# A change to a kernel

A Trainium2 kernel in raw Bass. Each change is traced through the code before it is run; then its result is given, and at the end why.

## The inputs

The reference program's inputs, by name, type and shape:

~~~text
x: float32 [1, 512, 512]
ctx_1024: float32 [1, 8192, 512]
itok_BxS_0_4095: int32 [1, 512]
itok_BxS2_1_4095: int32 [1, 8192]
L0_xattn_W_q: float32 [512, 512]
L0_xattn_b_q: float32 [512]
L0_xattn_W_kv: float32 [512, 1024]
L0_xattn_b_kv: float32 [1024]
L0_xattn_W_o: float32 [512, 512]
L0_xattn_b_o: float32 [512]
L0_attn_w_qkv: float32 [512, 1536]
L0_attn_w_o: float32 [512, 512]
L0_attn_log_scale: float32 [16]
L0_ffn_router_w: float32 [32, 512]
L0_ffn_router_bias: float32 [32]
L0_ffn_gate_w: float32 [32, 128, 512]
L0_ffn_up_w: float32 [32, 128, 512]
L0_ffn_down_w: float32 [32, 512, 128]
L0_ffn_sgate_w: float32 [512, 512]
L0_ffn_sup_w: float32 [512, 512]
L0_ffn_sdown_w: float32 [512, 512]
~~~

## The kernel

This version passes the check below. Parts that the changes do not touch are left out, as marked.

~~~python
import math
from contextlib import ExitStack
import concourse.bass as bass
# ... lines 4 to 9 stand in the diff
AX = mybir.AxisListType.X
T = 512
D = 512
NCH = 16
NE = 36
# ... lines 15 to 71 left out
VALUES_END = queue_
def on_pe(kt):
    return kt % 8 == 7
def sums_done(z):
    g, kt = z // 64, z % 64
# ... lines 77 to 88 stand in the diff
    with ExitStack() as top:
        program(nc, A, out, top)
def program(nc, A, out, top):
    def sem(name):
        return top.enter_context(nc.semaphore(name))
# ... lines 94 to 98 left out
    def load(queue, to, of):
        to, of = (a.bitcast(F32) if a.dtype == F32R else a for a in (to, of))
        return queue.dma_start(to, of)
    pe, act, dve, pool, sp = nc.tensor, nc.scalar, nc.vector, nc.gpsimd, nc.sync
    kscr = nc.dram_tensor("kscr", (4, NCH, 2, 128, 512), F32, kind="Internal").ap()
# ... lines 104 to 111 stand in the diff
    cst = sbp("cst", [128, 48])
    ones = sbp("ones", [128, 32])
    X = sbp("X", [128, 4, 512])
    st6 = sbp("st6", [128, 4, 6])
    mv = sbp("mv", [128, 4, 2])
# ... lines 117 to 294 left out
    def first_act():
        for h in range(2):
            load(act, posi[8:9, h * 512:(h + 1) * 512], A["pos_q"]).then_inc(pos_in, 16)
        load(act, posi[0:8, :], A["pos_k"].rearrange("o (b n) -> (o b) n", b=8)).then_inc(pos_in, 16)
        load(act, cosv[0:9, 0:256], A["c_sel"]).then_inc(pos_in, 16)
# ... lines 300 to 302 left out
        act.copy(yh[0][:, :, :], y[:, :, :]).then_inc(yh_done, 1)
        act.wait_ge(wk_in, 16)
        act.copy(Wh[:, :, 0:512], wk[:, :, :]).then_inc(w_high, 1)
        act.wait_ge(wv_in, 16)
        act.copy(Wh[:, :, 512:1024], wv[:, :, :]).then_inc(w_high, 1)
        for n, (c, u) in enumerate(UNITS):
# ... lines 309 to 313 left out
            if n == 8:
                for g in range(4):
                    act.wait_ge(q_proj, g + 1)
                    act.activation(qe[:, g, :], PS[:, (4, 5, 0, 1)[g], :], ACT.Identity,
                                   bias=cst[:, 8 + g:9 + g]).then_inc(q_out_ps, 1)
                    if g == 0:
                        act.activation(sinq, sinv[:, 1024:1536], ACT.Copy, scale=cst[:, 20:21]).then_inc(tables, 1)
# ... lines 321 to 323 left out
            if u < 4:
                if u == 0 and c > 1:
                    act.wait_ge(kl_done, c - 1)
                act.activation(kr[c % 2][:, u, :], PS[:, 6 + n % 2, :], ACT.Identity,
                               bias=cst[:, 12 + u:13 + u]).then_inc(kv_taken, 1)
# ... lines 329 to 338 left out
    def first_act_side(slot):
# ... lines 340 to 349 left out
        if slot == LAYER_NORM:
# ... lines 351 to 353 left out
            act.copy(wqh[:, :, :], wq[:, :, :]).then_inc(w_high, 1)
# ... lines 355 to 366 left out
        if slot in KEY_HIGH:
# ... lines 368 to 375 left out
            act.copy(khd[c % 2][:, g, 0:512], kr[c % 2][:, g, :]).then_inc(kh_done, 1)
        if slot in QUERY_HIGH:
            g = QUERY_HIGH[slot]
            act.wait_ge(q_turned, 4 * g + 4)
            act.copy(qh[:, g, :], qe[:, g, :]).then_inc(qh_done, 1)
        if slot in Y_HIGH:
# ... lines 382 to 386 left out
            act.copy(yh[c % 2][:, k, :], y[:, k, :]).then_inc(yh_done, 1)
        if slot == FIRST_KEYS:
            act.activation(rstd[:, 0:1], epst[:, 0:1], ACT.Exp)
    def act_rows(g):
        act.wait_ge(rows_made, g + 1)
        act.copy(nmT[32 * g:32 * g + 4, :], PS[0:4, 7 if g else 6, :]).then_inc(row_done, 1)
    def first_dve():
# ... lines 394 to 403 left out
        for i in range(3):
            dve.wait_ge(pos_spread, i + 1)
            dve.tensor_scalar(ang[:, i * 512:(i + 1) * 512], PS[:, i, :], cst[:, 0:1], None, ALU.mult).then_inc(angles, 1)
        dve.wait_ge(angles, 3)
        dve.tensor_scalar(nn[:, :], ang[:, :], INV2PI, MAGIC, ALU.mult, ALU.add).then_inc(angles, 1)
# ... lines 409 to 411 left out
        dve.scalar_tensor_tensor(ang[:, :], nn[:, :], -P2A, ang[:, :], ALU.mult, ALU.add).then_inc(angles, 1)
        dve.wait_ge(angles, 6)
        dve.scalar_tensor_tensor(ang[:, :], nn[:, :], -P2B, ang[:, :], ALU.mult, ALU.add).then_inc(angles, 1)
# ... lines 415 to 566 left out
        for j, to in enumerate((Wh, Wl)):
# ... lines 568 to 572 left out
        for row, part in ((0, 0), (32, 0), (64, 1)):
            load(sp, kp[i][row:row + 32, :, :],
                 kscr[g, c, part].rearrange("(h p) n -> p h n", h=4)).then_inc(k_in[i], 16)
    def load_v(n):
        load(sp, vt[n % 3], vscr[n // NCH, n % NCH].rearrange("p (j n) -> p j n", j=4)).then_inc(v_in[n % 3], 16)
    def first_sp():
        load(sp, ident[:, :], A["c_ident"]).then_inc(const_in, 16)
        load(sp, cst[:, :], A["cst"]).then_inc(const_in, 16)
        load_y(0)
        load(sp, wk[:, :, :], wkv_[:, :, 0:512]).then_inc(wk_in, 16)
        load(sp, wv[:, :, :], wkv_[:, :, 512:1024]).then_inc(wv_in, 16)
        load(sp, X[:, :, :], A["x"].rearrange("o (t p) d -> p (o t) d", p=128)).then_inc(x_in, 16)
        load(sp, wq[:, :, :], A["wq"].rearrange("(k p) n -> p k n", p=128)).then_inc(wq_in, 16)
        sp.wait_ge(yl_dve, 1)
        load_y(1)
        for slot in range(SLOTS):
            if slot == COSINES:
                sp.wait_ge(tables, 4)
                for hf in range(2):
                    for s in range(2):
                        for t, src in ((0, cosv), (1, nn if s == 0 else sinv)):
                            load(sp, cscr[:, hf, s, :, t, :], src[:, hf * 512:(hf + 1) * 512]).then_inc(table_out[hf], 16)
                    sp.wait_ge(table_out[hf], 64)
                    load_cs(hf)
            if slot == QUERY_LOW:
                sp.wait_ge(ql_done, 1)
                load(sp, qscr[0], qh[:, :, :]).then_inc(q_out, 16)
                load(sp, qscr[1], ql[:, :, :]).then_inc(q_out, 16)
# ... lines 601 to 612 left out
            if slot in KEY_LOW:
                c = KEY_LOW[slot]
                sp.wait_ge(kh_done, 4 * c + 4)
                load(sp, kscr[:, c, 0].rearrange("g p n -> p g n"), kh[c % 2][:, :, :]).then_inc(kh_out[c % 2], 16)
                sp.wait_ge(kl_done, c + 1)
                load(sp, kscr[:, c, 1].rearrange("g p n -> p g n"), kl[:, :, :]).then_inc(kl_out, 16)
# ... lines 619 to 631 left out
            if slot % 12 == 11 and slot < UNIT_SLOTS and UNITS[slot // 12][1] == 7:
                c = UNITS[slot // 12][0]
                sp.wait_ge(kv_taken, UNIT[c, 7] + 1)
                load(sp, vscr[:, c].rearrange("g p n -> p g n"), vo[:, :, :]).then_inc(v_out, 16)
# ... lines 636 to 653 left out
    O, DEN = PS[:, 6, :], PS[:, 7, :]
# ... lines 655 to 721 left out
    def second_act():
# ... lines 723 to 726 left out
        for p in range(STEPS):
# ... lines 728 to 739 left out
            if p == 17:
                act.wait_ge(rest_in, 48)
                act.copy(R[2][:, :, :], wo_f[:, :, :]).then_inc(wo_high, 1)
# ... lines 743 to 750 left out
    def take_output(g):
# ... lines 752 to 754 left out
        act.copy(on[g % 2][:, :], O).then_inc(o_taken, 1)
    def split_output(g):
        act.wait_ge(o_scaled, 2 * g + 2)
        act.activation(R[0][:, g, :], on[g % 2][:, :], ACT.Identity, bias=cst[:, 16 + g:17 + g]).then_inc(oT_high, 1)
# ... lines 759 to 771 left out
    def add_up(s):
# ... lines 773 to 784 left out
        else:
            dve.wait_ge(summed, 56 * g + nth - 1)
            dve.tensor_tensor(a[:, :, :], a[:, :, :], P[s % 4][:, :, :], ALU.add).then_inc(summed, 1)
    def scale_output(g):
# ... lines 789 to 793 left out
        dve.tensor_tensor(o[:, :], o[:, :], rec[:, :], ALU.mult).then_inc(o_scaled, 1)
    def low_output(g):
        dve.wait_ge(oT_high, g + 1)
        dve.scalar_tensor_tensor(R[1][:, g, :], on[g % 2][:, :], cst[:, 16 + g:17 + g], R[0][:, g, :].bitcast(F32),
                                 ALU.add, ALU.subtract).then_inc(oT_low, 1)
    def second_pool():
# ... lines 800 to 804 left out
        for p in range(STEPS):
# ... lines 806 to 812 left out
            if 128 <= s < 144 and s % 4 == 1:
# ... lines 814 to 816 left out
                pool.tensor_tensor(X[:, t, :], X[:, t, :], bo[:, :], ALU.add).then_inc(x_bias, 1)
# ... lines 818 to 839 left out
    def second_sp():
# ... lines 841 to 845 left out
        load(sp, n2[:, :], A["c_pos"].to_broadcast([128, 512])).then_inc(rest_in, 16)
        load(sp, wo_f[:, :, :], A["wo_x"].rearrange("(k p) n -> p k n", p=128)).then_inc(rest_in, 16)
        load(sp, bo[:, :], A["b_o"].to_broadcast([128, 512])).then_inc(rest_in, 16)
        for p in range(STEPS):
            if p == 2 * 200 + 1:
                sp.wait_ge(den_made, 3)
                for i in range(2):
                    load(sp, W0[i][:, :, :], wqkv[:, :, i * 512:(i + 1) * 512]).then_inc(qw_in, 16)
# ... lines 854 to 864 left out
    wqkv = A["w_qkv"].rearrange("(k p) n -> p k n", p=128)
# ... lines 866 to 872 left out
    last_, sbe = stack()
    first_pair = sbe("first_pair", [128, 3072])
    rounded, sbr = stack()
    ws = [[sbr(f"w{p_}{x_}", [128, 4, 512], F32R) for p_ in "qk"] for x_ in "hl"]
    rounded.close()
    Wp = sbe("Wp", [128, 3, 3072])
    rw = sbe("rw", [128, 4, 32])
    rb = sbe("rb", [128, 32])
# ... lines 881 to 887 stand in the diff
    qk = [sbq(f"qk{i}", [128, 4, 512]) for i in range(2)]
    swp = [sbq(f"swp{i}", [128, 512]) for i in range(2)]
    idr = sbq("idr", [128, 128], F32R)
    mask = sbq("mask", [128, 256])
# ... lines 892 to 894 left out
    recx = sbq("recx", [128, 512])
    rt = [sbq(f"rt{i}", [128, 512]) for i in range(2)]
    P2 = [xT] + [sbq(f"P2{i}", [128, 4, 512]) for i in (1, 2)]
    PT = [sbq(f"PT{j}", [128, 4, 512 - 128 * j]) for j in range(4)]
# ... lines 899 to 905 stand in the diff
    early_high, roots, xT1_high = (sem("early_high"), sem("roots"),
                                                  sem("xT1_high"))
    vw_high, side_act, raised, at_high = sem("vw_high"), sem("side_act"), sem("raised"), sem("at_high")
    wo2_high, xT2_act = sem("wo2_high"), sem("xT2_act")
    o3_done, qw_low, norms, xT1_low, rotated = (sem("o3_done"), sem("qw_low"), sem("norms"), sem("xT1_low"),
# ... lines 911 to 913 left out
    xT2_dve = sem("xT2_dve")
    w_lows = sem("w_lows")
    pair_in = [sem(f"pair_in{i}") for i in range(11)]
    slot_of = [first_pair[:, :], Wp[:, 0, :], Wp[:, 1, :], Wp[:, 2, :],
               cs2[:, :, :, :].rearrange("p a b c -> p (a b c)")[:, 0:3072]]
    def load_pair(n):
        e = 32 + 2 * n if n < 2 else 2 * (n - 2)
        i = SLOT[n]
        load(sp, slot_of[i].rearrange("p (e n) -> p e n", e=2),
             A["w_e"][e:e + 2].rearrange("e p n -> p e n")).then_inc(pair_in[i], 16)
# ... lines 924 to 971 left out
    def turn_input(nth, made, spare):
        for _ in range(18):
            pe.matmul(PS[:, spare, :], R[3][:, 0, 0:128], R[3][:, 0, :], start=True, stop=True)
        for t in range(4):
            pe.wait_ge(norms, 17 * nth + 14 + t)
# ... lines 977 to 1085 left out
    def third_act():
# ... lines 1087 to 1089 left out
        act.activation(cs2[:, 1, :, :], cs2[:, 1, :, :], ACT.Sin, scale=cst[:, 20:21]).then_inc(sincos, 1)
        act.activation(cs2[:, 0, :, :], cs2[:, 0, :, :], ACT.Sin, scale=-1.0, bias=hpi[:, 0:1]).then_inc(sincos, 1)
        act.wait_ge(o3_done, 2)
        act.activation(R[0][:, 3, :], o3[:, :], ACT.Identity, bias=cst[:, 19:20]).then_inc(early_high, 1)
        act.wait_ge(qw_in, 32)
        act.copy(wh[0][:, :, :], W0[0][:, :, :]).then_inc(early_high, 1)
        act.copy(wh[1][:, :, :], W0[1][:, :, :]).then_inc(early_high, 1)
        act.activation(dmy[:, 0:1], epst[:, 0:1], ACT.Sqrt)
        act.wait_ge(norms, 12)
        act.activation(rstd[:, :], mv[:, :, 1], ACT.Sqrt, bias=epst[:, 0:1]).then_inc(roots, 1)
        split_high(xT1_made, xT1_high)
        act.wait_ge(vw_in, 32)
        act.copy(wh[2][:, :, :], at_[:, :, :]).then_inc(vw_high, 1)
        act.copy(idr[:, :], ident[:, :]).then_inc(vw_high, 1)
        act.copy(mkr[:, :], mask[:, 0:128]).then_inc(vw_high, 1)
# ... lines 1105 to 1107 left out
        for u in range(12):
# ... lines 1109 to 1120 left out
            if 2 < u < 7:
# ... lines 1122 to 1124 left out
                act.copy(R[2][:, u - 3, :], W0[0][:, u - 3, :]).then_inc(wo2_high, 1)
# ... lines 1126 to 1129 left out
        act.wait_ge(norms, 17 + 12)
        act.activation(rstd[:, :], mv[:, :, 1], ACT.Sqrt, bias=epst[:, 0:1]).then_inc(roots, 1)
        for t in (0, 2):
            act.wait_ge(xT2_made, t + 1)
            act.copy(xT[:, :, t * 128:(t + 1) * 128],
                     PS[:, 4 + t, :].rearrange("p (c n) -> p c n", c=4)).then_inc(xT2_act, 1)
    def take_projection(part, u):
# ... lines 1137 to 1140 left out
        else:
            act.copy((qk[1] if part == 1 else V2)[:, u, :], PS[:, side_bank(k), :]).then_inc(side_act, 1)
# ... lines 1143 to 1155 left out
    def take_turned(u):
# ... lines 1157 to 1161 left out
        act.copy(turned_to(qt, j), PS[:, side_bank(k), :].rearrange("p (h n) -> p h n", h=4)).then_inc(side_act, 1)
    def take_shares(g):
# ... lines 1164 to 1167 left out
        act.copy(rt[g % 2][:, :], PS[:, side_bank(k), :]).then_inc(side_act, 1)
    def high_attention(g):
        act.wait_ge(at_done, g + 1)
        act.copy(R[0][:, g, :], at_[:, g, :]).then_inc(at_high, 1)
    def norm_input(nth, bank):
        for qt in range(4):
            dve.wait_ge(outs, 4 * nth + qt + 1)
            dve.tensor_tensor(X[:, qt, :], X[:, qt, :], PS[:, bank + qt, :], ALU.add).then_inc(norms, 1)
            dve.wait_ge(norms, 17 * nth + 3 * qt + 1)
            dve.bn_stats(st6[:, qt, :], X[:, qt, :]).then_inc(norms, 1)
            dve.wait_ge(norms, 17 * nth + 3 * qt + 2)
            dve.bn_aggr(mv[:, qt, :], st6[:, qt, :]).then_inc(norms, 1)
        dve.wait_ge(roots, nth + 1)
        dve.reciprocal(rstd[:, :], rstd[:, :]).then_inc(norms, 1)
        dve.wait_ge(norms, 17 * nth + 13)
        for qt in range(4):
            dve.tensor_scalar(xn2[:, qt, :], X[:, qt, :], mv[:, qt, 0:1], rstd[:, qt:qt + 1],
                              ALU.subtract, ALU.mult).then_inc(norms, 1)
# ... lines 1186 to 1191 left out
    def third_dve():
# ... lines 1193 to 1196 left out
        dve.tensor_tensor(o3[:, :], o3[:, :], rec3[:, :], ALU.mult).then_inc(o3_done, 1)
        dve.wait_ge(early_high, 1)
        dve.scalar_tensor_tensor(R[1][:, 3, :], o3[:, :], cst[:, 19:20], R[0][:, 3, :].bitcast(F32),
                                 ALU.add, ALU.subtract).then_inc(o3_done, 1)
# ... lines 1201 to 1225 left out
        for t in (1, 3):
            dve.wait_ge(xT2_made, t + 1)
            dve.tensor_copy(xT[:, :, t * 128:(t + 1) * 128],
                            PS[:, 4 + t, :].rearrange("p (c n) -> p c n", c=4)).then_inc(xT2_dve, 1)
    def rotate(part, g):
# ... lines 1231 to 1239 left out
        dve.tensor_tensor(x, x, cs2[:, 0, g, :], ALU.mult).then_inc(rotated, 1)
        dve.tensor_tensor(z, z, cs2[:, 1, g, :], ALU.mult).then_inc(rotated, 1)
        dve.wait_ge(rotated, n + 3)
        dve.tensor_tensor(x, x, z, ALU.add).then_inc(rotated, 1)
# ... lines 1244 to 1259 left out
    def weighted(g):
# ... lines 1261 to 1266 left out
        dve.tensor_copy(recx[:, :].rearrange("p (h o) -> p h o", o=32),
                        den[:, c].rearrange("p (h o) -> p h o", o=1).to_broadcast([128, 16, 32])).then_inc(shares, 1)
        side_emptied(dve, SIDE["share", g])
        dve.wait_ge(pv2_made, g + 1)
        if g == 0:
            dve.wait_ge(w_lows, 8)
        dve.tensor_tensor(at_[:, g, :], PS[:, 7, :], rt[g % 2][:, :], ALU.mult).then_inc(at_done, 1)
    def low_attention(g):
        dve.wait_ge(at_high, g + 1)
# ... lines 1276 to 1282 stand in the diff
        pool.wait_ge(vw_high, 1)
        for k in range(4):
            pool.tensor_tensor(wl[2][:, k, :], at_[:, k, :], wh[2][:, k, :].bitcast(F32), ALU.subtract).then_inc(w_lows, 1)
        pool.wait_ge(side_made, SIDE["project", 2, 3] + 1)
        for k in range(4):
            pool.wait_ge(wo2_high, k + 1)
            pool.tensor_tensor(R[3][:, k, :], W0[0][:, k, :], R[2][:, k, :].bitcast(F32), ALU.subtract).then_inc(w_lows, 1)
    def third_sp():
        sp.wait_ge(den_made, 4)
        load(sp, at_[:, :, :], wqkv[:, :, 1024:1536]).then_inc(vw_in, 16)
        load(sp, mask[:, :], A["c_mask"]).then_inc(vw_in, 16)
        load(sp, rw[:, :, :], A["router_w"].rearrange("(k p) n -> p k n", p=128)).then_inc(router_in, 16)
        load(sp, rb[:, :], A["router_b"].to_broadcast([128, 32])).then_inc(router_in, 16)
        sp.wait_ge(qw_low, 1)
# ... lines 1297 to 1302 stand in the diff
            load_pair(n)
# ... lines 1304 to 1311 stand in the diff
    third_pool()
    third_sp()
    third.close()
    fourth, sbm = stack()
    lg = sbm("lg", [128, 4, 32])
# ... lines 1317 to 1323 stand in the diff
    over = sbm("over", [128, 4, 32])
    place = sbm("place", [128, 4, 32])
    gap = sbm("gap", [128, 32])
    steps = sbm("steps", [128, 32, 7])
# ... lines 1328 to 1346 stand in the diff
    slot_of += [Wq[:, i, :] for i in range(3)]
    G = plain[:, :].rearrange("p (t j d) -> p t j d", t=4, j=4)
    first_rows, gap_rows, tile_rows, step_rows = rows[:, 0:32], rows[:, 32:64], rows[:, 64:95], rows[:, 95:102]
    def weights(n, b):
        return slot_of[SLOT[n]][:, 1536 * b:1536 * (b + 1)]
    def gate_up(n, b, k):
# ... lines 1353 to 1407 stand in the diff
                                gate_up(n, b, k), start=k == 0, stop=k == 3)
# ... lines 1409 to 1415 stand in the diff
    def pair_down(i):
        n = load_of(i)
        pe.wait_ge(hT_done, i + 1)
        if i > 1:
            pe.wait_ge(o_done, i - 1)
        for b in halves(i):
            ins = pe.matmul(PS[64 * b:64 * b + 64, 2 + i % 2, :], hT[i % 2][:, 64 * b:64 * b + 64],
# ... lines 1423 to 1444 stand in the diff
                turn_tokens(i + 1)
            if i < PAIRS:
                pair_products(i)
            if 0 < i <= PAIRS:
# ... lines 1449 to 1490 stand in the diff
        dve.memset(sel8[:, :, 4:8], 3.0e38).then_inc(choice, 1)
# ... lines 1492 to 1498 stand in the diff
        for t in range(4):
            dve.max(m8[:, t, :], lg[:, t, :]).then_inc(choice, 1)
        dve.wait_ge(choice, 7)
        dve.tensor_copy(sel8[:, :, 0:4], m8[:, :, 0:4]).then_inc(choice, 1)
        dve.wait_ge(choice, 8)
# ... lines 1504 to 1510 stand in the diff
        dve.wait_ge(ranks, 1)
        dve.tensor_tensor(steps[:, :, :], count.rearrange("p (e o) -> p e o", o=1).to_broadcast([128, 32, 7]),
                          step_rows.rearrange("p (o s) -> p o s", o=1).to_broadcast([128, 32, 7]), ALU.is_gt).then_inc(choice, 1)
        dve.scalar_tensor_tensor(place[:, :, :], rank, -1.0, of_tokens(first_rows), ALU.mult, ALU.add).then_inc(choice, 1)
# ... lines 1515 to 1528 stand in the diff
        dve.tensor_tensor(over[:, :, :], over[:, :, :], of_tokens(gap[:, :]), ALU.mult).then_inc(choice, 1)
        dve.wait_ge(choice, 27)
        dve.tensor_tensor(place[:, :, :], place[:, :, :], over[:, :, :], ALU.subtract).then_inc(choice, 1)
        dve.wait_ge(choice, 28)
        for t in range(4):
# ... lines 1534 to 1539 stand in the diff
                          tile_rows.rearrange("p (k o) -> p k o", o=1).to_broadcast([128, 31, 32]), ALU.is_le).then_inc(shares4, 1)
# ... lines 1541 to 1547 stand in the diff
        dve.wait_ge(shares4, 3)
        dve.tensor_tensor(c4, place[:, :, :].rearrange("p t (o e) -> p t o e", o=1).to_broadcast([128, 4, 4, 32]),
                          a8[:, :, 0:4].rearrange("p t (j o) -> p t j o", o=1).to_broadcast([128, 4, 4, 32]),
                          ALU.is_equal).then_inc(shares4, 1)
        dve.reciprocal(total[:, :], total[:, :]).then_inc(shares4, 1)
        dve.wait_ge(shares4, 5)
        dve.tensor_tensor(c4, c4, exps[:, :, :].rearrange("p t (o e) -> p t o e", o=1).to_broadcast([128, 4, 4, 32]),
                          ALU.mult).then_inc(shares4, 1)
        dve.wait_ge(shares4, 6)
        dve.tensor_reduce(wj[:, :, :], c4, AX, ALU.add).then_inc(shares4, 1)
        dve.wait_ge(shares4, 7)
        dve.tensor_tensor(wj[:, :, :], wj[:, :, :], total[:, :].rearrange("p (t o) -> p t o", o=1).to_broadcast([128, 4, 4]),
                          ALU.mult).then_inc(shares4, 1)
        dve.wait_ge(shares4, 8)
        dve.tensor_reduce(wsum[:, :], wj[:, :, :], AX, ALU.add).then_inc(shares4, 1)
        dve.wait_ge(shares4, 9)
        dve.tensor_scalar(wsum[:, :], wsum[:, :], 1e-12, None, ALU.max).then_inc(shares4, 1)
        dve.wait_ge(shares4, 10)
        dve.reciprocal(wsum[:, :], wsum[:, :]).then_inc(shares4, 1)
        dve.wait_ge(shares4, 11)
# ... lines 1568 to 1587 stand in the diff
        shared_hidden(0)
# ... lines 1589 to 1602 stand in the diff
                                  ALU.mult).then_inc(h_made, 1)
            if i:
                z = i - 1
                r = 64 * len(halves(z))
                dve.wait_ge(h_turned, z + 1)
# ... lines 1608 to 1688 stand in the diff
    fourth_pool()
    fourth_sp()
    fourth.close()
    last_.close()
    cross.close()
    base.close()
def kernel(**inputs):
    import numpy as np
# ... lines 1697 to 1699 left out
    I = {k: np.asarray(v) for k, v in inputs.items()}
    f = np.float32
    ar = {}
    ar["x"] = I["x"]
    ar["y"] = np.ascontiguousarray(I["ctx_1024"][0].reshape(NCH, 512, 4, 128).transpose(0, 3, 2, 1)).reshape(NCH, 128, 2048)
    ar["pos_q"] = I["itok_BxS_0_4095"]
    ar["pos_k"] = I["itok_BxS2_1_4095"]
    ar["wo_x"] = I["L0_xattn_W_o"]
    ar["b_o"] = I["L0_xattn_b_o"].reshape(1, 512)
    perm_x = np.arange(512)
    hd_, hf_, pr_ = np.meshgrid(np.arange(4), np.arange(2), np.arange(16), indexing="ij")
    perm = np.concatenate([((4 * g + hd_) * 32 + 2 * pr_ + hf_).ravel() for g in range(4)])
    ar["wq"] = np.ascontiguousarray(I["L0_xattn_W_q"][:, perm_x])
    ar["wkv"] = np.ascontiguousarray(I["L0_xattn_W_kv"][:, np.concatenate([perm_x, 512 + np.arange(512)])])
    cols = np.concatenate([perm, 512 + perm, 1024 + np.arange(512)])
    ar["w_qkv"] = np.ascontiguousarray(I["L0_attn_w_qkv"][:, cols])
    ar["w_o"] = I["L0_attn_w_o"]
    invf = (f(1.0) / np.power(f(10000.0), np.arange(0, 32, 2, dtype=f) / f(32))).astype(f)
    gam = np.array((14.134725142, 21.022039639, 25.01085758, 30.424876126, 32.935061588, 37.586178159, 40.918719012,
                    43.327073281, 48.005150881, 49.773832478, 52.970321478, 56.446247697, 59.347044003, 60.831778525,
                    65.112544048, 67.079810529), dtype=f)
    inv2 = (f(1.0) / (gam / gam[0])).astype(f)
    p = np.arange(128)
    cst = np.zeros((128, 48), f)
    cst[:, 0] = invf[p % 16]
    cst[:, 2] = inv2[p % 16]
    cst[:, 3] = invf[p % 16]
    cst[:, 20] = np.where(p % 32 < 16, -1.0, 1.0)
    cst[:, 21] = p
    for g in range(4):
        cst[:, 4 + g] = I["L0_attn_log_scale"][4 * g + p // 32]
        cst[:, 8 + g] = I["L0_xattn_b_q"][perm_x[128 * g + p]]
        cst[:, 12 + g] = I["L0_xattn_b_kv"][perm_x[128 * g + p]]
        cst[:, 16 + g] = I["L0_xattn_b_kv"][512 + 128 * g + p]
    ar["cst"] = cst
    ar["c_ident"] = np.eye(128, dtype=f)
    sel = np.zeros((9, 256), f)
    sel[p // 16, p] = 1.0
    sel[8, 128:] = 1.0
# ... lines 1739 to 1744 stand in the diff
    ar["c_mask"] = np.concatenate([below, below.T], axis=1)
    ar["router_w"] = np.ascontiguousarray(I["L0_ffn_router_w"].T)
    ar["router_b"] = I["L0_ffn_router_bias"].reshape(1, 32)
    gate = np.concatenate([I["L0_ffn_gate_w"], I["L0_ffn_sgate_w"].reshape(4, 128, 512)])
    up = np.concatenate([I["L0_ffn_up_w"], I["L0_ffn_sup_w"].reshape(4, 128, 512)])
    down = np.concatenate([I["L0_ffn_down_w"].transpose(0, 2, 1),
                           I["L0_ffn_sdown_w"].reshape(512, 4, 128).transpose(1, 2, 0)])
    w_e = np.empty((NE, 128, 1536), f)
    w_e[:, :, 0:512] = gate.reshape(NE, 128, 4, 128).transpose(0, 3, 2, 1).reshape(NE, 128, 512)
    w_e[:, :, 512:1024] = up.reshape(NE, 128, 4, 128).transpose(0, 3, 2, 1).reshape(NE, 128, 512)
    w_e[:, :, 1024:1536] = down
    ar["w_e"] = w_e
    nc = _bacc.Bacc("TRN2", target_bir_lowering=False, num_devices=1, dynamic_dma_scratch_size=2048)
    feed, A = {}, {}
    for name, a in ar.items():
        a = np.ascontiguousarray(a)
        feed["in_" + name] = a
        A[name] = nc.dram_tensor("in_" + name, a.shape, _mybir.dt.from_np(a.dtype), kind="ExternalInput").ap()
    out = nc.dram_tensor("out_0", (1, 512, 512), _mybir.dt.float32, kind="ExternalOutput").ap()
    build(nc, A, out)
    r = _run(nc, [feed], core_ids=[0])
    return r.results[0]["out_0"]
~~~

## The check

Each version is built for the chip and then run in the instruction-level simulator with its race detector on. The run must end, and the outputs must be finite and agree with the reference within bounds. A version can fail by a data race, a semaphore race, a deadlock, NaN or inf, wrong values, a read of memory that it has not written, or a refusal by the build. The simulator fills memory that was never written with NaN and refuses most reads of bytes that still belong to an earlier tile.

## Change 1, to the kernel above

~~~diff
--- before.py
+++ after.py
@@ -4,6 +4,7 @@
 from concourse import mybir
 F32 = mybir.dt.float32
 F32R = mybir.dt.float32r
+BF16 = mybir.dt.bfloat16
 I32 = mybir.dt.int32
 ALU = mybir.AluOpType
 ACT = mybir.ActivationFunctionType
@@ -77,12 +78,16 @@
     return 56 * g + kt - kt // 8 + (not on_pe(kt))
 SLOTS_1 = 2048
 PAIRS = 32
-SLOT = list(range(11)) + [0, 2, 3, 4, 5, 6, 7] + [8, 9, 10, 0, 2, 3, 4, 7, 8, 9, 10, 0, 2, 3, 4, 7]
+NXS = 6
+NO = 4
+SLOT = list(range(11)) + [0, 1, 2, 3, 4, 5, 6] + [7, 8, 9, 10, 0, 1, 2, 3, 4, 7, 8, 9, 10, 0, 1, 2]
 def slot_use(n):
     before = [k for k in range(n) if SLOT[k] == SLOT[n]]
     return len(before), before[-1] if before else None
 def landed(n):
-    return sum(16 if k < 18 or k == 33 else 32 for k in range(n + 1) if SLOT[k] == SLOT[n] and (k < 18) == (n < 18))
+    return sum(16 if k < 18 or k == 33 else 32 for k in range(n + 1) if SLOT[k] == SLOT[n] )
+def freed_by(n):
+    return slot_use(n)[1]
 def halves(i):
     return range(2 if i < PAIRS - 1 else 1)
 def build(nc, A, out):
@@ -104,8 +109,9 @@
     vscr = nc.dram_tensor("vscr", (4, NCH, 128, 512), F32, kind="Internal").ap()
     cscr = nc.dram_tensor("cscr", (8, 2, 2, 16, 2, 512), F32, kind="Internal").ap()
     qscr = nc.dram_tensor("qscr", (4, 128, 4, 512), F32, kind="Internal").ap()
-    xscr = nc.dram_tensor("xscr", (2 * SLOTS_1, 512), F32, kind="Internal").ap()
-    oscr = nc.dram_tensor("oscr", (2 * SLOTS_1 - 64, 512), F32, kind="Internal").ap()
+    xscr = nc.dram_tensor("xscr", (512, 512), F32, kind="Internal").ap()
+    oscr = nc.dram_tensor("oscr", (2048, 512), F32, kind="Internal").ap()
+    tscr = nc.dram_tensor("tscr", (2 * SLOTS_1, 1), I32, kind="Internal").ap()
     PS = top.enter_context(nc.psum_tensor("PS", [128, 8, 512], F32))
     base, sbp = stack()
     ident = sbp("ident", [128, 128])
@@ -881,7 +887,10 @@
     rows = sbe("rows", [128, 102])
     tri = sbe("tri", [128, 128])
     V2 = sbe("V2", [128, 4, 512])
-    zero = sbe("zero", [128, 512])
+    nobody = sbe("nobody", [128, PAIRS], I32)
+    tri_b = sbe("tri_b", [128, 128], BF16)
+    ones_b = sbe("ones_b", [128, 128], BF16)
+    token = sbe("token", [128, 16], I32)
     xT = sbe("xT", [128, 4, 512])
     third, sbq = stack()
     xn2 = V2
@@ -899,7 +908,7 @@
     at_ = sbq("at", [128, 4, 512])
     wh, wl = ws[0] + [R[2]], ws[1] + [R[3]]
     vw_in, router_in = sem("vw_in"), sem("router_in")
-    blank, xs_out = sem("blank"), sem("xs_out")
+    blank = sem("blank")
     outs, xT1_made, side_made, scored, pv2_made = (sem("outs"), sem("xT1_made"), sem("side_made"), sem("scored"),
                                                    sem("pv2_made"))
     xT2_made = sem("xT2_made")
@@ -1276,7 +1285,10 @@
         dve.tensor_tensor(R[1][:, g, :], at_[:, g, :], R[0][:, g, :].bitcast(F32), ALU.subtract).then_inc(at_low, 1)
     def third_pool():
         pool.wait_ge(den_made, 4)
-        pool.memset(zero[:, :], 0.0).then_inc(blank, 1)
+        pool.memset(nobody[:, :], 1 << 20).then_inc(blank, 1)
+        pool.memset(ones_b[:, :], 1.0).then_inc(blank, 1)
+        pool.wait_ge(router_in, 80)
+        pool.tensor_copy(tri_b[:, :], tri[:, :]).then_inc(blank, 1)
         pool.wait_ge(early_high, 3)
         for k in range(4):
             pool.tensor_tensor(wl[1][:, k, :], W0[1][:, k, :], wh[1][:, k, :].bitcast(F32), ALU.subtract).then_inc(w_lows, 1)
@@ -1297,6 +1309,7 @@
         load(sp, W0[0][:, :, :], A["w_o"].rearrange("(k p) n -> p k n", p=128)).then_inc(qw_in, 16)
         load(sp, rows[:, :], A["c_rows"].to_broadcast([128, 102])).then_inc(router_in, 16)
         load(sp, tri[:, :], A["c_tri"]).then_inc(router_in, 16)
+        load(sp, token[:, :], A["c_token"]).then_inc(router_in, 16)
         load_pair(0)
         sp.wait_ge(side_made, SIDE["project", 1, 3] + 1)
         for n in range(1, 4):
@@ -1304,8 +1317,7 @@
         sp.wait_ge(rotated, 32)
         load_pair(4)
         sp.wait_ge(blank, 1)
-        load(sp, xscr.rearrange("(r p) d -> p r d", p=128),
-             zero[:, :].rearrange("p (o d) -> p o d", o=1).to_broadcast([128, SLOTS_1 // 64, 512])).then_inc(vw_in, 16)
+        load(sp, tscr.rearrange("(p i) o -> p (i o)", i=PAIRS), nobody[:, :]).then_inc(vw_in, 16)
     third_pe()
     third_act()
     third_dve()
@@ -1317,7 +1329,7 @@
     m8 = sbm("m8", [128, 4, 8])
     sel8 = sbm("sel8", [128, 4, 8])
     M = sbm("M", [128, 4, 32])
-    ones_m = sbm("ones_m", [128, 128])
+    Mb = sbm("Mb", [128, 4, 32], BF16)
     shift4 = sbm("shift4", [128, 4])
     exps = sbm("exps", [128, 4, 32])
     total = sbm("total", [128, 4])
@@ -1328,19 +1340,22 @@
     tiles = [sbm(f"tiles{i}", [128, 64]) for i in range(2)]
     a8 = sbm("a8", [128, 4, 8])
     at_slot = sbm("at_slot", [128, 4, 4], I32)
+    row = sbm("row", [128, 4, 4], I32)
+    whose = sbm("whose", [128, PAIRS], I32)
+    whose_x = sbm("whose_x", [128, PAIRS], I32)
     owner = sbm("owner", [128, 31])
-    w_row = sbm("w_row", [128, 31], I32)
+    w_expert = sbm("w_expert", [128, 31], I32)
     cmp_ = sbm("cmp", [128, 992])
     wj = sbm("wj", [128, 4, 4])
     wsum = sbm("wsum", [128, 4])
     hs = [sbm(f"hs{i}", [128, 512]) for i in range(2)]
     sgs = sbm("sgs", [128, 512])
-    xs = [sbm(f"xs{i}", [128, 512]) for i in range(4)]
+    xs = [sbm(f"xs{i}", [128, 512]) for i in range(NXS)]
     xsT = [sbm(f"xsT{i}", [128, 4, 128]) for i in range(2)]
     sg = [sbm(f"sg{i}", [128, 128]) for i in range(2)]
     h = [sbm(f"h{i}", [128, 128]) for i in range(2)]
     hT = [sbm(f"hT{i}", [128, 128]) for i in range(2)]
-    O = [sbm(f"O{i}", [128, 512]) for i in range(3)]
+    O = [sbm(f"O{i}", [128, 512]) for i in range(NO)]
     Wq = sbm("Wq", [128, 3, 3072])
     slot_of += [plain[:, 3072 * i:3072 * (i + 1)] for i in range(2)]
     slot_of += [W0_[:, :, :, :].rearrange("p a b c -> p (a b c)")[:, 0:3072]]
@@ -1353,55 +1368,55 @@
         return weights(n, b)[:, 0:1024].rearrange("p (u k n) -> p u k n", u=2, k=4)[:, :, k, :]
     def load_of(i):
         return 2 + i
-    xs_in = [sem(f"xs_in{i}") for i in range(4)]
-    o_out = [sem(f"o_out{i}") for i in range(3)]
-    more_in = {i: sem(f"more_in{i}") for i in sorted(set(SLOT[18:]))}
+    x_kept, table_made, table_in, x_out = sem("x_kept"), sem("table_made"), sem("table_in"), sem("x_out")
+    xs_in = [sem(f"xs_in{i}") for i in range(NXS)]
+    o_out = [sem(f"o_out{i}") for i in range(NO)]
     g_in = [sem(f"g_in{t}") for t in range(4)]
     routed, ranks, shared_out = sem("routed"), sem("ranks"), sem("shared_out")
     xs_turned, gu_made, h_turned, out_made = sem("xs_turned"), sem("gu_made"), sem("h_turned"), sem("out_made")
     exps_done, silu_done, o_done = sem("exps_done"), sem("silu_done"), sem("o_done")
     choice, shares4 = sem("choice"), sem("shares4")
     xsT_done, h_made, hT_done, x_done = sem("xsT_done"), sem("h_made"), sem("hT_done"), sem("x_done")
-    SHARED = ((4, 5), (2, 3), (4, 5), (6, 7))
+    SHARED = ((4, 5), (2, 3), (4, 5), (4, 5))
     def shared_products(e):
         for i in range(2):
             for k in range(4):
+                if e == 0 and i == 0 and k == 2:
+                    rank_choices()
                 ins = pe.matmul(PS[:, SHARED[e][i], :], weights(e // 2, e % 2)[:, i * 512 + k * 128:i * 512 + (k + 1) * 128],
                                 xT[:, k, :], start=k == 0, stop=k == 3)
             ins.then_inc(gu_made, 1)
-    def hidden(e):
-        return e + 1 if e < 2 else PAIRS + e + 1
     def shared_down(e):
-        pe.wait_ge(h_made, hidden(e))
+        pe.wait_ge(h_made, e + 1)
         for t in range(4):
             if e == 0 and t == 2:
                 pe.wait_ge(h_made, 2)
             ins = pe.matmul(PS[:, t, :], hs[e % 2][:, t * 128:(t + 1) * 128], weights(e // 2, e % 2)[:, 1024:1536],
-                            start=e % 2 == 0, stop=e % 2 == 1)
+                            start=e == 0, stop=e == 3)
         ins.then_inc(shared_out, 1)
     def rank_choices():
         pe.wait_ge(choice, 14)
-        pe.wait_ge(blank, 2)
+        pe.wait_ge(blank, 3)
         for to in range(4):
             for t in range(to + 1):
-                pe.matmul(PS[:, 6, 32 * to:32 * to + 32], (tri if t == to else ones_m)[:, :], M[:, t, :],
+                pe.matmul(PS[:, 6, 32 * to:32 * to + 32], (tri_b if t == to else ones_b)[:, :], Mb[:, t, :],
                           start=t == 0, stop=t == to)
         for t in range(4):
-            ins = pe.matmul(PS[:, 7, 128:160], ones_m[:, :], M[:, t, :], start=t == 0, stop=t == 3)
+            ins = pe.matmul(PS[:, 7, 128:160], ones_b[:, :], Mb[:, t, :], start=t == 0, stop=t == 3)
         ins.then_inc(ranks, 1)
     def turn_tokens(i):
-        pe.wait_ge(xs_in[i % 4], 16 * (i // 4 + 1))
+        pe.wait_ge(xs_in[i % NXS], 16 * (i // NXS + 1))
         if i > 1:
             pe.wait_ge(xsT_done, i - 1)
         for k in range(4):
-            ins = pe.transpose(PS[:, 6 + i % 2, k * 128:(k + 1) * 128], xs[i % 4][:, k * 128:(k + 1) * 128], ident[:, :])
+            ins = pe.transpose(PS[:, 6 + i % 2, k * 128:(k + 1) * 128], xs[i % NXS][:, k * 128:(k + 1) * 128], ident[:, :])
         ins.then_inc(xs_turned, 1)
     def pair_products(i):
         n = load_of(i)
         pe.wait_ge(xsT_done, i + 1)
-        pe.wait_ge((pair_in if n < 18 else more_in)[SLOT[n]], landed(n))
+        pe.wait_ge(pair_in[SLOT[n]], landed(n))
         if i > 1:
-            pe.wait_ge(h_made, 2 + i - 1)
+            pe.wait_ge(h_made, 4 + i - 1)
         for k in range(4):
             for b in halves(i):
                 ins = pe.matmul(PS[64 * b:64 * b + 64, 4 + i % 2, 0:256], xsT[i % 2][:, k, 64 * b:64 * b + 64],
@@ -1409,7 +1424,7 @@
         ins.then_inc(gu_made, 1)
     def turn_hidden(i):
         r = 64 * len(halves(i))
-        pe.wait_ge(h_made, 2 + i + 1)
+        pe.wait_ge(h_made, 4 + i + 1)
         if i > 1:
             pe.wait_ge(hT_done, i - 1)
         pe.transpose(PS[:, i % 2, 0:r], h[i % 2][0:r, :], ident[0:r, 0:r]).then_inc(h_turned, 1)
@@ -1423,22 +1438,24 @@
                             weights(n, b)[:, 1024:1536], start=True, stop=True)
         ins.then_inc(out_made, 1)
     def fourth_pe():
-        pe.wait_ge(xT2_act, 2)
-        pe.wait_ge(xT2_dve, 2)
-        pe.wait_ge(router_in, 64)
+        pe.wait_ge(router_in, 80)
         for t in range(4):
+            pe.wait_ge((xT2_act, xT2_dve)[t % 2], t // 2 + 1)
             for k in range(4):
                 ins = pe.matmul(PS[:, 7, 32 * t:32 * t + 32], xT[:, k, t * 128:(t + 1) * 128], rw[:, k, :],
                                 start=k == 0, stop=k == 3)
         ins.then_inc(routed, 1)
         pe.wait_ge(pair_in[SLOT[0]], landed(0))
         shared_products(0)
-        rank_choices()
         pe.wait_ge(pair_in[SLOT[1]], landed(1))
         shared_products(1)
         shared_down(0)
-        shared_down(1)
+        for e in (2, 3):
+            pe.wait_ge(h_made, e)
+            shared_products(e)
+            shared_down(e - 1)
         turn_tokens(0)
+        shared_down(3)
         pe.wait_ge(x_done, 4)
         for i in range(PAIRS + 2):
             if i + 1 < PAIRS:
@@ -1449,42 +1466,32 @@
                 turn_hidden(i - 1)
             if i > 1:
                 pair_down(i - 2)
-            if i >= PAIRS:
-                pe.wait_ge(h_made, 2 + PAIRS)
-                shared_products(2 + i - PAIRS)
-        pe.wait_ge(o_done, PAIRS)
-        shared_down(2)
-        shared_down(3)
     def fourth_act():
+        act.wait_ge(norms, 34)
+        load(act, xscr.rearrange("(t p) d -> p t d", p=128), xn2[:, :, :]).then_inc(x_kept, 16)
         act.wait_ge(choice, 15)
         for t in range(4):
             act.activation(exps[:, t, :], lg[:, t, :], ACT.Exp, bias=shift4[:, t:t + 1],
                            accum_out=total[:, t:t + 1]).then_inc(exps_done, 1)
-        shared_silu(0)
-        shared_silu(1)
+        for e in range(4):
+            act.wait_ge(gu_made, 2 * e + 1)
+            if e:
+                act.wait_ge(h_made, e)
+            act.activation(sgs[:, :], PS[:, SHARED[e][0], :], ACT.Silu).then_inc(silu_done, 1)
         for i in range(PAIRS + 2):
             if i < PAIRS:
                 r = 64 * len(halves(i))
-                act.wait_ge(gu_made, 4 + i + 1)
+                act.wait_ge(gu_made, 8 + i + 1)
                 if i > 1:
-                    act.wait_ge(h_made, 2 + i - 1)
+                    act.wait_ge(h_made, 4 + i - 1)
                 act.activation(sg[i % 2][0:r, :], PS[0:r, 4 + i % 2, 0:128], ACT.Silu).then_inc(silu_done, 1)
             if i > 1:
                 z = i - 2
                 r = 64 * len(halves(z))
                 act.wait_ge(out_made, z + 1)
-                if z > 2:
-                    act.wait_ge(o_out[z % 3], 16 * (z // 3))
-                act.copy(O[z % 3][0:r, :], PS[0:r, 2 + z % 2, :]).then_inc(o_done, 1)
-        shared_silu(2)
-        shared_silu(3)
-    def gates(e):
-        return 2 * e + 1 if e < 2 else PAIRS + 2 * e + 1
-    def shared_silu(e):
-        act.wait_ge(gu_made, gates(e))
-        if e:
-            act.wait_ge(h_made, hidden(e - 1) if e != 2 else 2)
-        act.activation(sgs[:, :], PS[:, SHARED[e][0], :], ACT.Silu).then_inc(silu_done, 1)
+                if z >= NO:
+                    act.wait_ge(o_out[z % NO], 16 * (z // NO))
+                act.copy(O[z % NO][0:r, :], PS[0:r, 2 + z % 2, :]).then_inc(o_done, 1)
     def of_tokens(a):
         return a.rearrange("p (o e) -> p o e", o=1).to_broadcast([128, 4, 32])
     def choose():
@@ -1492,7 +1499,7 @@
         dve.memset(tiles[0][:, 0:32], 0.0)
         dve.memset(tiles[1][:, 0:32], 0.0).then_inc(choice, 1)
         dve.wait_ge(routed, 1)
-        dve.wait_ge(router_in, 64)
+        dve.wait_ge(router_in, 80)
         dve.tensor_tensor(lg[:, :, :], PS[:, 7, 0:128].rearrange("p (t e) -> p t e", t=4), of_tokens(rb[:, :]),
                           ALU.add).then_inc(choice, 1)
         dve.wait_ge(choice, 3)
@@ -1504,7 +1511,7 @@
         for t in range(4):
             dve.match_replace(M[:, t, :], sel8[:, t, :], lg[:, t, :], -3.0e38).then_inc(choice, 1)
         dve.wait_ge(choice, 12)
-        dve.tensor_scalar(M[:, :, :], M[:, :, :], -3.0e38, None, ALU.is_equal).then_inc(choice, 2)
+        dve.tensor_scalar(Mb[:, :, :], M[:, :, :], -3.0e38, None, ALU.is_equal).then_inc(choice, 2)
         dve.tensor_scalar(shift4[:, :], m8[:, :, 0], -1.0, None, ALU.mult).then_inc(choice, 1)
     def give_slots():
         rank, count = PS[:, 6, 0:128].rearrange("p (t e) -> p t e", t=4), PS[:, 7, 128:160]
@@ -1515,14 +1522,14 @@
         dve.wait_ge(choice, 16)
         dve.tensor_reduce(tiles[0][:, 32:64], steps[:, :, :], AX, ALU.add).then_inc(choice, 1)
         dve.wait_ge(choice, 17)
-        dve.tensor_tensor(place[:, :, :], place[:, :, :], M[:, :, :], ALU.mult).then_inc(choice, 1)
+        dve.tensor_tensor(place[:, :, :], place[:, :, :], Mb[:, :, :], ALU.mult).then_inc(choice, 1)
         for i in range(5):
             s = 1 << i
             dve.wait_ge(choice, (18, 20, 22, 23, 24)[i])
             dve.tensor_tensor(tiles[(i + 1) % 2][:, 32:64], tiles[i % 2][:, 32:64], tiles[i % 2][:, 32 - s:64 - s],
                               ALU.add).then_inc(choice, 1)
             if i == 0:
-                dve.scalar_tensor_tensor(over[:, :, :], rank, 64.0, M[:, :, :], ALU.is_ge, ALU.mult).then_inc(choice, 1)
+                dve.scalar_tensor_tensor(over[:, :, :], rank, 64.0, Mb[:, :, :], ALU.is_ge, ALU.mult).then_inc(choice, 1)
         dve.wait_ge(choice, 25)
         dve.scalar_tensor_tensor(gap[:, :], tiles[1][:, 31:63], 64.0, gap_rows, ALU.mult, ALU.add).then_inc(choice, 1)
         dve.wait_ge(choice, 26)
@@ -1534,6 +1541,11 @@
             dve.max(a8[:, t, :], place[:, t, :]).then_inc(choice, 1)
         dve.wait_ge(choice, 32)
         dve.tensor_scalar(at_slot[:, :, :], a8[:, :, 0:4], -1.0, 8192.0, ALU.mult, ALU.add).then_inc(choice, 1)
+        dve.wait_ge(choice, 33)
+        dve.tensor_scalar(row[:, :, :], at_slot[:, :, :], 127, 5, ALU.bitwise_and, ALU.logical_shift_left).then_inc(choice, 1)
+        dve.tensor_scalar(at_slot[:, :, :], at_slot[:, :, :], 7, None, ALU.logical_shift_right).then_inc(choice, 1)
+        dve.wait_ge(choice, 35)
+        dve.tensor_tensor(row[:, :, :], row[:, :, :], at_slot[:, :, :], ALU.bitwise_or).then_inc(choice, 1)
     def find_owners():
         c3 = cmp_[:, :].rearrange("p (k e) -> p k e", e=32)
         dve.tensor_tensor(c3, tiles[1][:, 32:64].rearrange("p (o e) -> p o e", o=1).to_broadcast([128, 31, 32]),
@@ -1541,7 +1553,7 @@
         dve.wait_ge(shares4, 1)
         dve.tensor_reduce(owner[:, :], c3, AX, ALU.add).then_inc(shares4, 1)
         dve.wait_ge(shares4, 2)
-        dve.tensor_scalar(w_row[:, :], owner[:, :], 128.0, cst[:, 21:22], ALU.mult, ALU.add).then_inc(shares4, 1)
+        dve.tensor_scalar(w_expert[:, :], owner[:, :], 31.0, None, ALU.min).then_inc(shares4, 1)
     def weigh_choices():
         c4 = cmp_[:, 0:512].rearrange("p (t j e) -> p t j e", t=4, j=4)
         dve.wait_ge(exps_done, 4)
@@ -1568,20 +1580,16 @@
         dve.tensor_tensor(wj[:, :, :], wj[:, :, :], wsum[:, :].rearrange("p (t o) -> p t o", o=1).to_broadcast([128, 4, 4]),
                           ALU.mult).then_inc(shares4, 1)
     def shared_hidden(e):
-        dve.wait_ge(silu_done, hidden(e))
-        dve.wait_ge(gu_made, gates(e) + 1)
+        dve.wait_ge(silu_done, e + 1)
+        dve.wait_ge(gu_made, 2 * e + 2)
         if e > 1:
             dve.wait_ge(shared_out, e - 1)
         dve.tensor_tensor(hs[e % 2][:, :], sgs[:, :], PS[:, SHARED[e][1], :], ALU.mult).then_inc(h_made, 1)
     def empty_tokens(i):
         dve.wait_ge(xs_turned, i + 1)
         if i > 1:
-            dve.wait_ge(gu_made, 4 + i - 1)
+            dve.wait_ge(gu_made, 8 + i - 1)
         dve.tensor_copy(xsT[i % 2][:, :, :], PS[:, 6 + i % 2, :].rearrange("p (k n) -> p k n", k=4)).then_inc(xsT_done, 1)
-    def add_shared(parts):
-        dve.wait_ge(shared_out, parts)
-        for t in range(4):
-            dve.tensor_tensor(X[:, t, :], X[:, t, :], PS[:, t, :], ALU.add).then_inc(x_done, 1)
     def fourth_dve():
         choose()
         give_slots()
@@ -1589,14 +1597,20 @@
         find_owners()
         shared_hidden(1)
         weigh_choices()
+        shared_hidden(2)
+        dve.wait_ge(table_in, 16)
+        dve.tensor_scalar(whose_x[:, :], whose[:, :], 2, None, ALU.logical_shift_right).then_inc(shares4, 1)
+        shared_hidden(3)
         empty_tokens(0)
-        add_shared(2)
+        dve.wait_ge(shared_out, 4)
+        for t in range(4):
+            dve.tensor_tensor(X[:, t, :], X[:, t, :], PS[:, t, :], ALU.add).then_inc(x_done, 1)
         for i in range(PAIRS + 1):
             if i + 1 < PAIRS:
                 empty_tokens(i + 1)
             if i < PAIRS:
                 r = 64 * len(halves(i))
-                dve.wait_ge(silu_done, 2 + i + 1)
+                dve.wait_ge(silu_done, 4 + i + 1)
                 if i > 1:
                     dve.wait_ge(h_turned, i - 1)
                 dve.tensor_tensor(h[i % 2][0:r, :], sg[i % 2][0:r, :], PS[0:r, 4 + i % 2, 128:256],
@@ -1608,81 +1622,82 @@
                 if z > 1:
                     dve.wait_ge(out_made, z - 1)
                 dve.tensor_copy(hT[z % 2][:, 0:r], PS[:, z % 2, 0:r]).then_inc(hT_done, 1)
-        shared_hidden(2)
-        shared_hidden(3)
+        dve.wait_ge(shares4, 13)
         dve.wait_ge(x_done, 4)
-        add_shared(4)
-        dve.wait_ge(shares4, 12)
-        dve.wait_ge(x_done, 8)
         for t in range(4):
-            dve.wait_ge(g_in[t], 64)
+            dve.wait_ge(g_in[t], 16)
             for j in range(4):
                 if j:
-                    dve.wait_ge(x_done, 8 + 4 * t + j)
+                    dve.wait_ge(x_done, 4 + 4 * t + j)
                 dve.scalar_tensor_tensor(X[:, t, :], G[:, t, j, :], wj[:, t, j:j + 1], X[:, t, :],
                                          ALU.mult, ALU.add).then_inc(x_done, 1)
+    def fetch_tokens(i):
+        if i >= NXS:
+            pool.wait_ge(xs_turned, i - NXS + 1)
+        pool.indirect_dma_start(xs[i % NXS][:, :], None, xscr, bass.IndirectOffsetOnAxis(ap=whose_x[:, i:i + 1], axis=0),
+                                bounds_check=511, oob_is_err=False).then_inc(xs_in[i % NXS], 16)
+    def store_outputs(i):
+        r = 64 * len(halves(i))
+        pool.wait_ge(o_done, i + 1)
+        pool.indirect_dma_start(oscr, bass.IndirectOffsetOnAxis(ap=whose[0:r, i:i + 1], axis=0), O[i % NO][0:r, :], None,
+                                bounds_check=2047, oob_is_err=False).then_inc(o_out[i % NO], 16)
     def fourth_pool():
+        pool.wait_ge(xT2_act, 2)
         pool.wait_ge(xT2_dve, 2)
-        pool.memset(ones_m[:, :], 1.0).then_inc(blank, 1)
-        pool.wait_ge(choice, 33)
+        for i in range(NXS):
+            ins = pool.memset(xs[i][:, :], 0.0)
+        ins.then_inc(blank, 1)
+        pool.wait_ge(choice, 36)
         pool.wait_ge(vw_in, 48)
         for t in range(4):
             for j in range(4):
-                pool.indirect_dma_start(xscr, bass.IndirectOffsetOnAxis(ap=at_slot[:, t, j:j + 1], axis=0), xn2[:, t, :], None,
-                                        bounds_check=2 * SLOTS_1 - 1, oob_is_err=False).then_inc(xs_out, 16)
-        pool.wait_ge(shares4, 3)
-        for n in range(18, 34):
-            before = slot_use(n)[1]
-            if before < 2:
-                pool.wait_ge(shared_out, 2 * before + 2)
-            else:
-                pool.wait_ge(out_made, before - 1)
-            for b in range(2 if n < 33 else 1):
-                k = 2 * (n - 18) + b
-                pool.indirect_dma_start(weights(n, b), None, A["w_e"].rearrange("e p n -> (e p) n"),
-                                        bass.IndirectOffsetOnAxis(ap=w_row[:, k:k + 1], axis=0),
-                                        bounds_check=32 * 128 - 1, oob_is_err=False).then_inc(more_in[SLOT[n]], 16)
-        for i in range(3):
-            pool.wait_ge(o_out[i], 16 * len(range(i, PAIRS, 3)))
-        pool.wait_ge(out_made, PAIRS)
-        for t in range(4):
-            for j in range(4):
-                pool.indirect_dma_start(G[:, t, j, :], None, oscr,
-                                        bass.IndirectOffsetOnAxis(ap=at_slot[:, t, j:j + 1], axis=0),
-                                        bounds_check=2 * SLOTS_1 - 65, oob_is_err=False).then_inc(g_in[t], 16)
-    def load_tokens(i):
-        load(sp, xs[i % 4][:, :], xscr[128 * i:128 * i + 128, :]).then_inc(xs_in[i % 4], 16)
-    def store_pair(i):
-        r = 64 * len(halves(i))
-        sp.wait_ge(o_done, i + 1)
-        load(sp, oscr[128 * i:128 * i + r, :], O[i % 3][0:r, :]).then_inc(o_out[i % 3], 16)
+                pool.indirect_dma_start(tscr, bass.IndirectOffsetOnAxis(ap=row[:, t, j:j + 1], axis=0),
+                                        token[:, 4 * t + j:4 * t + j + 1], None,
+                                        bounds_check=2 * SLOTS_1 - 1, oob_is_err=False).then_inc(table_made, 16)
+        pool.wait_ge(shares4, 13)
+        pool.wait_ge(x_kept, 16)
+        pool.wait_ge(blank, 4)
+        for i in range(NXS):
+            fetch_tokens(i)
+        for i in range(PAIRS + 2):
+            if i + NXS < PAIRS:
+                fetch_tokens(i + NXS)
+            if i > 1:
+                store_outputs(i - 2)
+    def load_further(n, b):
+        k = 2 * (n - 18) + b
+        e = sp.value_load(w_expert[0:1, k:k + 1], min_val=0, max_val=31)
+        load(sp, weights(n, b), A["w_e"][bass.ds(e, 1)].rearrange("e p n -> (e p) n")).then_inc(pair_in[SLOT[n]], 16)
     def fourth_sp():
         sp.wait_ge(outs, 8)
         sp.wait_ge(at_low, 4)
         sp.wait_ge(w_lows, 12)
-        for n in range(5, 9):
+        for n in range(5, 11):
             load_pair(n)
-        sp.wait_ge(xs_out, 16 * 16)
-        for i in range(4):
-            load_tokens(i)
-        load_pair(9)
-        load_pair(10)
-        sp.wait_ge(shared_out, 2)
-        load_pair(11)
-        for i in range(PAIRS + 2):
-            if i + 4 < PAIRS:
-                sp.wait_ge(xs_turned, i + 1)
-                load_tokens(i + 4)
-            if i > 1:
-                store_pair(i - 2)
-                if i - 2 < 6:
-                    sp.wait_ge(out_made, i - 1)
-                    load_pair(12 + i - 2)
+        sp.wait_ge(table_made, 256)
+        load(sp, whose[:, :], tscr.rearrange("(p i) o -> p (i o)", i=PAIRS)).then_inc(table_in, 16)
+        sp.wait_ge(shares4, 3)
+        for n in range(11, 34):
+            before = freed_by(n)
+            if before < 2:
+                sp.wait_ge(shared_out, 2 * before + 2)
+            else:
+                sp.wait_ge(out_made, before - 1)
+            if n < 18:
+                load_pair(n)
+            else:
+                for b in halves(n - 2):
+                    load_further(n, b)
+        for i in range(NO):
+            sp.wait_ge(o_out[i], 16 * len(range(i, PAIRS, NO)))
+        sp.wait_ge(out_made, PAIRS)
         for t in range(4):
-            sp.wait_ge(x_done, 8 + 4 * t + 4)
-            load(sp, out[0, t * 128:(t + 1) * 128, :], X[:, t, :]).then_inc(o_out[t % 3], 16)
-        for i in range(3):
-            sp.wait_ge(o_out[i], 16 * (len(range(i, PAIRS, 3)) + len(range(i, 4, 3))))
+            load(sp, G[:, t, :, :].rearrange("p j d -> p (j d)"),
+                 oscr.rearrange("(t p j) d -> t p (j d)", p=128, j=4)[t]).then_inc(g_in[t], 16)
+        for t in range(4):
+            sp.wait_ge(x_done, 4 + 4 * t + 4)
+            load(sp, out[0, t * 128:(t + 1) * 128, :], X[:, t, :]).then_inc(x_out, 16)
+        sp.wait_ge(x_out, 64)
     fourth_pe()
     fourth_act()
     fourth_dve()
@@ -1739,6 +1754,7 @@
     ar["c_sel"] = sel
     e = np.arange(32, dtype=f)
     ar["c_rows"] = np.concatenate([8192 - 64 * e, SLOTS_1 - 64 - 64 * e, e[0:31], 64 * e[1:8]]).reshape(1, 102).astype(f)
+    ar["c_token"] = (4 * (p[:, None] + 128 * (np.arange(16)[None, :] // 4)) + np.arange(16)[None, :] % 4).astype(np.int32)
     ar["c_tri"] = (p[:, None] < p[None, :]).astype(f)
     ar["c_pos"] = np.arange(512, dtype=f).reshape(1, 512)
     below = np.where(p[None, :] <= p[:, None], 0.0, NEG).astype(f)
~~~

### Trace

1. Hunks in order.
- `BF16`, `NXS = 6`, `NO = 4`; new `SLOT`; `landed` counts all loads on one semaphore; `freed_by`.
- DRAM: `xscr` (512,512), `oscr` (2048,512), new `tscr` (4096,1) int32.
- `zero` replaced by `nobody`, `tri_b`, `ones_b`, `token`; `xs_out` dropped.
- `third_pool`: two memsets, a `tri_b` copy, all on `blank`.
- `third_sp`: `token` load on `router_in`; `tscr` filled from `nobody` on `vw_in`.
- Fourth buffers: `Mb`, `row`, `whose`, `whose_x`, `w_expert`, six `xs`, four `O`.
- Semaphores `x_kept`, `table_made`, `table_in`, `x_out`; `more_in` dropped.
- PE: `SHARED[3] = (4, 5)`; `rank_choices` inside `shared_products(0)`; `shared_down` is one group over e = 0..3; router waits per tile.
- ACT: `xn2` stored to `xscr`; four shared Silus first.
- DVE: `Mb`, `row`, `w_expert`, `whose_x`; counters shifted.
- Pool: `xs` memsets, token scatter, indirect gathers and stores.
- SP: weight loads, `value_load`, plain `G` loads. Host: `c_token`.

2. `router_in`: `rw`, `rb`, `rows`, `tri`, `token` give 80, matching the three waits. Does the new `pool.wait_ge(router_in, 80)` close a cycle? Those loads follow `sp.wait_ge(qw_low, 1)`. The quoted `third_pool` increments only `blank` and `w_lows`; the producer of `qw_low` is left out. No printed line forms a cycle.

3. `blank`: `nobody` 1, `ones_b` 2, `tri_b` 3, last `xs` memset 4. PE waits for 3, Pool for 4 before gathering. `sp.wait_ge(blank, 1)` is met first by the `nobody` memset, the first incrementer in Pool's stream. All increments come from one engine.

4. Index arithmetic. `choice`: `at_slot` 33, `row` 34, shift 35, the or 36; Pool waits for 36. Slot s maps to `(s & 127) * 32 | s >> 7`, at most 4095 for s below 4096; `tscr` viewed as `(p i)` with i = 32 puts it at partition `s & 127`, pair `s >> 7`. `token` is 4·(p + 128t) + j, at most 2047; `whose_x` is that shifted by 2, at most 511. `oscr` row `(t p j)` is 512t + 4p + j, equal to the token value. Empty slots hold 1<<20 and 1<<18, beyond both bounds, and are skipped; `xs` was zeroed, so transposes read written bytes.

5. The neighbours after `dve.wait_ge(choice, 33)`: the `row` instruction reads `at_slot`, and the next one overwrites `at_slot` in place with no wait between. Is this write-after-read ordered? The Trainium skill, page "PSUM — Partial Sum Buffer", gives VectorE a strict FIFO queue, and the Trainium skill, page "VectorE: DVE Perf Modes", says the next op starts after the pipe empties; its warning concerns read-after-write, and the following read of both results sits behind `choice >= 35`. The hazard is weak but has no semaphore behind it, so a race report stays possible.

6. Shared-expert counters. `gu_made` 1..8, `silu_done` and `h_made` 1..4, pairs offset by 8 and 4. e = 2 rewrites banks 4,5 after `h_made >= 2`; e = 3 after `h_made >= 3`, when both readers of e = 2 are done. `shared_down(0)` writes bank 0,1, then waits `h_made >= 2` before banks 2,3. `hs[0]` is rewritten at e = 2 after `shared_out >= 1`. Banks 0..3 accumulate from e = 0 to 3 with one start each; the `X` add waits `shared_out >= 4`, and PE waits `x_done >= 4` before reusing them. The rank matmuls inserted in the bank 4 group write banks 6 and 7 only, after `choice >= 14`.

7. Deadlock test across the new order. DVE: `shared_hidden(2)`, `table_in`, `whose_x` (`shares4` 3 + 9 + 1 = 13), `shared_hidden(3)`, `empty_tokens(0)`. `table_in` needs SP past `table_made >= 256` (16 scatters); before it SP issues loads 5..10 without new waits. Pool then needs `shares4 >= 13` and `x_kept`, whose wait `norms >= 34` is 2 × 17. PE's `turn_tokens(0)` precedes `shared_down(3)`; DVE runs `empty_tokens(0)` before waiting for `shared_out >= 4`. No cycle. Bank 6 and 7 transposes follow the rank reads through `choice` 36, the scatter and `xs_in`.

8. Weight slots. n = 11 takes slot 0, before = 0, wait `shared_out >= 2`. n = 12 takes slot 1, before = 1, wait `shared_out >= 4`. n = 13: before 2, `out_made >= 1` (pair 0). n = 18: slot 7, before 7, `out_made >= 6`. n = 22: slot 0, before 11, `out_made >= 10`; n = 33: slot 2, before 24, `out_made >= 23`. Every predecessor is at least nine loads back, so no cycle. `landed(18)` = 16 + 32 = 48; both halves are needed, and the next load on a slot waits for its consumer. `landed(33)` = 16 + 16 + 32 + 16. `w_expert` columns 0..30 fit; it is read after `shares4 >= 3`.

9. `xs` reuse: gather 6 waits `xs_turned >= 1`, gather 31 `xs_turned >= 26`. `O` reuse: z = 4 waits `o_out[0] >= 16`; Pool issues store 0 at i = 2, after gather 8, which needs `xs_turned >= 3`, reached at PE iteration 1. No cycle.

10. `oscr` writes. All 32 stores scatter into `oscr` with disjoint token rows. Store 1 waits only for `o_done >= 2`, not for store 0's `o_out`. The rows differ by data, so no byte is shared; whether the detector tracks actual rows, the Trainium skill does not say. The 16 `tscr` scatters are alike, with distinct slots. The plain `G` loads read all 2048 rows, so each of a token's four choices needs a valid slot: `a8` holds the four non-zero places, each slot lying in pairs 0..30 or the first 64 rows of pair 31 (overflow below 2048 + 1984). They wait 128 on each `o_out` and `out_made >= 32`, which frees slots 5, 6 under `G`.

11. SBUF. `last_`: −2048 + 128 + 256 + 256 + 64 = −1344 bytes. Fourth: −512 + 256 + 64 + 256 + 4096 + 2048 = +6208. Net +4864 bytes per partition; the total cannot be formed from the printed lines.

12. Aliasing. The moved `act` load reads `xn2`, which is `V2` in `last_`, alive throughout. `xs`, `O` and `Wq` shift over freed third-phase space. The `xs` memsets wait for `xT2_act >= 2` and `xT2_dve >= 2`, after the last transposes. `Wq` loads 9 and 10 now issue after only `outs >= 8`, `at_low >= 4`, `w_lows >= 12`, having lost the `xs_out` wait; the remaining third-phase readers touch `X`, `V2`, `rstd`, `mv` and others such as `st6` and `ident`, none printed as third-stack buffers. Addresses are left out.

13. Legality. Zero-one values are exact in bf16 and the matmuls write fp32 PSUM. Here the bit operations on int32 pair only with bit operations. `value_load` runs 31 times on SP, consuming registers; the limit is not stated. The scatter source has a four-byte row, legal though slow.

14. Weighing. Counters, indices and reuse waits all close, and no fault is certain. Residual risks, in order met: a build refusal over space, registers or bf16 matmul, the unwaited `at_slot` overwrite, and concurrent scatters. The riskiest new access is the full read of `oscr`, closed by the `o_out[i]` waits in `fourth_sp`. The forecast is a pass, with moderate confidence.

Verdict before the run: it passes the check (chance of passing: 50 in 100).

### Result

The version failed with a data race.

~~~text
PsumBankConflict: PSUM bank conflict (core 0): DVE READ(PS) and the earlier PE WRITE(PS) both use PSUM bank 7, partitions 0-31, and nothing orders them: the earlier instruction is PE instruction #6562 and engine DVE is only synchronized with PE instructions through #6559.
Prior Instruction I-15419 :  PE Matmult out=[dt.float32@PS_set+3584:[[4096, 128], [1, 32]]] in=[dt.float32@rw_set+64:[[128, 128], [1, 32]], dt.float32@xT_set+1024:[[2048, 128], [1, 128]]] start_tensor_calc=False stop_tensor_calc=False tile_size=(128, 128) tile_position=(0, 0) 
Current Instruction I-15371 : DVE TensorCopy wait:S[xT2_made]>=4 out=[dt.float32@xT_set+384:[[2048, 128], [512, 4], [1, 128]]] in=[dt.float32@PS_set+3584:[[4096, 128], [1, 512]]]  update:S[xT2_dve]++1
~~~

## Trying a fix

The message sets a DVE read of bank 7 against an earlier PE write there. The read, `PS_set+3584` to `xT_set+384`, is the copy of tile t = 3 from `PS[:, 4 + t, :]`; it waits for `xT2_made` 4 and raises `xT2_dve` to 2. The write, #6562, takes `rw_set+64` and `xT_set+1024`, so it is the router matmul t = 0, k = 2 into `PS[:, 7, 0:32]`. DVE is synchronized only through #6559. The change moved the waits into the loop: t = 0 waits for `xT2_act` 1 alone, and `xT2_dve` 2 comes at t = 3. That guards the `xT` columns, not the bank. All router output lies in bank 7, so a repair can hold its first write until the last DVE copy is done. Another bank would meet `SHARED` or the ranks. Banks 4, 5 and 6 are first written by later products behind all four copies.

~~~diff
--- before.py
+++ after.py
@@ -1441,5 +1441,8 @@
         pe.wait_ge(router_in, 80)
         for t in range(4):
-            pe.wait_ge((xT2_act, xT2_dve)[t % 2], t // 2 + 1)
+            if t == 0:
+                pe.wait_ge(xT2_dve, 2)
+            if t % 2 == 0:
+                pe.wait_ge(xT2_act, t // 2 + 1)
             for k in range(4):
                 ins = pe.matmul(PS[:, 7, 32 * t:32 * t + 32], xT[:, k, t * 128:(t + 1) * 128], rw[:, k, :],
~~~

With `xT2_dve` 2 awaited before the first router matmul, the DVE read of bank 7 precedes every write there, and tiles 1 and 3 of `xT` are covered; ACT's tiles keep their own waits. Neither copy waits for the router, so no cycle arises, and no count or space changes. The run stopped before most of the fourth phase, so the `at_slot` overwrite, the data-dependent scatters and gathers, `value_load` and the reused weight slots remain untested. A pass is somewhat likelier than not. Chance of passing: 66 in 100.

The patched version passed the check.

The run confirms that bank 7 needed the wait on the last DVE copy, and shows no second fault; the patched version was not run on a chip. The patch cures the fault. It gives up the overlap of the first router matmuls with the DVE copies, while tile 2 keeps its later wait. "Another bank would meet `SHARED` or the ranks" is false: bank 1 meets neither, though its earlier users are left out.

## Why change 1 failed

The deciding rule is in the Trainium skill, "PSUM — Partial Sum Buffer": two engines on one bank × quadrant need a semaphore between them. Before the change, both waits at the head of `fourth_pe`, `pe.wait_ge(xT2_act, 2)` and `pe.wait_ge(xT2_dve, 2)`, held every router matmul until banks 4 to 7 were emptied. A chip could be harmed, depending on timing: that page reports `PSUM_COLLISION` and wrong reads, and the code lets tiles 0 to 2 overwrite columns 0 to 95 before the copy reads them.

The trace in hindsight. Step 1 recorded "router waits per tile", and no later step returned to those waits, though steps 2, 6 and 7 read other lines of that hunk. The two removed waits were never listed with what they protected: the matmul's destination as well as the reads of `xT`. Step 12 even met the same pair of waits on the `xs` memsets.

The printed code was enough to find the fault. Step 14's "reuse waits all close" is therefore false, and so is its "no fault is certain".

Step 5 overstated its page, which adds that an op that is not held starts earlier. The unwaited `at_slot` overwrite also stands in the patched version, and that pass settles nothing about the chip. Step 2's "Those loads follow `sp.wait_ge(qw_low, 1)`" is false of two of the five: `rw` and `rb` are loaded before that wait. The counts in steps 7, 8, 9 and 11 recount correctly.

To carry over. When one wait ahead of a matmul loop is split into per-tile waits on the input, check each trip's output bank too: every earlier access by another engine to that PSUM bank, in the quadrants that the matmul writes, must already be covered by the waits passed so far.
